# A change to a kernel

A Trainium2 kernel in raw Bass for eight cores. Each change is traced through the code before it is run; then its result is given, and at the end why.

## The inputs

From the reference program:

~~~python
kernel_name = 'mk_recurrent_d1_jaxref_1024_f14e6c'
~~~

The reference program's inputs, by name, type and shape, before any split over the cores:

~~~text
L0_attn_x: float32 [4, 4096, 1024]
L0_attn_Wq: float32 [1024, 1024]
L0_attn_bq: float32 [1024]
L0_attn_Wk: float32 [1024, 1024]
L0_attn_bk: float32 [1024]
L0_attn_Wv: float32 [1024, 1024]
L0_attn_bv: float32 [1024]
L0_attn_Wo: float32 [1024, 1024]
L0_attn_norm_w: float32 [64]
L0_ffn_gate_w: float32 [8, 1024]
L0_ffn_gate_b: float32 [8]
L0_ffn_expert_w: float32 [8, 1024, 1024]
L0_ffn_expert_b: float32 [8, 1024]
~~~

## The kernel

This version passes the check below. Parts that the changes do not touch are left out, as marked.

~~~python
import numpy as np
import ml_dtypes
import concourse.bass as bass
import concourse.mybir as mybir
from concourse.bass_utils import run_bass_kernel_spmd
from contextlib import ExitStack
F32 = mybir.dt.float32
BF16 = mybir.dt.bfloat16
U32 = mybir.dt.uint32
AF = mybir.ActivationFunctionType
ALU = mybir.AluOpType
AX = mybir.AxisListType
BF = ml_dtypes.bfloat16
# ... lines 14 to 22 stand in the diff
def make_cfg(S=4096, D=1024, NH=16, NE=8):
    cfg = dict(S=S, D=D, NH=NH, DH=64, NE=NE)
    cfg["C2"] = NH // 2
    cfg["KI"] = D // 128
    cfg["RC"] = S // 128
# ... lines 28 to 33 left out
def build_program(cfg):
    nc = bass.Bass("TRN2", target_bir_lowering=False)
    S, D, KI, C2, RC = cfg["S"], cfg["D"], cfg["KI"], cfg["C2"], cfg["RC"]
    SO, RCO, NE, NQG = cfg["SO"], cfg["RCO"], cfg["NE"], cfg["NQG"]
    NG = S // 512
    NGO = SO // 512
    NTILE = (2 * SO + 127 * NE) // 128
    dt = nc.dram_tensor
    x_d = dt("x", [S, D], F32, kind="ExternalInput")
    wq_d = dt("wq", [C2, 128, D], F32, kind="ExternalInput")
    wk_d = dt("wk", [C2, 128, D], F32, kind="ExternalInput")
    wv_d = dt("wv", [2, 4, 128, KI * 128], F32, kind="ExternalInput")
    wo_d = dt("wo", [C2, 128, D], F32, kind="ExternalInput")
    we_d = dt("we", [2 * KI, 4, 128, NE * 128], F32, kind="ExternalInput")
# ... lines 48 to 50 left out
    bqT_d = dt("bqT", [128, C2], F32, kind="ExternalInput")
    bkT_d = dt("bkT", [128, C2], F32, kind="ExternalInput")
# ... lines 53 to 61 left out
    s0_d = dt("slots0", [NTILE * 128, 2], U32, kind="ExternalInput")
    qsp_d = dt("qsp", [C2, 128, SO], BF16)
    kv_d = dt("kvsp", [NQG, C2, 128, 4, 512], BF16)
    zsp_d = dt("zsp", [C2, 128, SO], BF16)
    xn_d = dt("xnrows", [SO + 128, D], BF16)
    slot_d = dt("slots", [NTILE * 128, 2], U32)
    y_d = dt("yslots", [NTILE * 128, D], F32)
    out_d = dt("out", [SO, D], F32, kind="ExternalOutput")
    tiles = []
    for g in range(NG):
        tiles += [(g, "K", q) for q in range(4)]
        if g < NGO:
            tiles += [(g, "Q", q) for q in range(4)]
        tiles += [(g, "V", r) for r in range(4)]
    NT = len(tiles)
    n_kq = np.cumsum([t[1] != "V" for t in tiles])
    n_q = np.cumsum([t[1] == "Q" for t in tiles])
    n_v = np.cumsum([t[1] == "V" for t in tiles])
# ... lines 80 to 93 stand in the diff
            shapes.append((n, kn, j // 4 * 2048 + par * 512 + j % 4 * 128,
                           max(0, 128 * p), p >= 0 and par == 0))
# ... lines 96 to 115 stand in the diff
        if k + 1 < NTILE:
            chunks.append(("T", k + 1, 0))
        chunks.append(("H", k, 1))
    NLAST = len(chunks)
    chunks += [("B", rc, half) for rc in range(ROWS_IN) for half in range(2)]
    NBIAS = len(chunks)
    for rc in range(ROWS_IN):
        chunks += [("O", rc, 0), ("O", rc, 1)]
# ... lines 124 to 127 left out
    chunk_no = {ch: c for c, ch in enumerate(chunks)}
    pieces = []
    for c in range(NCH):
        if chunks[c][0] == "B":
            pieces.append((c, 0, 1, True))
        elif chunks[c][0] == "T":
            pieces.append((c, 0, KI, True))
# ... lines 135 to 137 left out
    stage = [(p[0] >= NLAST) + (p[0] >= NBIAS) for p in pieces]
    windows = [(CH_FROM, CH_TO), (B_FROM, B_TO), (O_FROM, O_TO)]
    def plan():
# ... lines 141 to 159 left out
        at = [([], []) for _ in range(NB + LAG // 2)]
# ... lines 161 to 206 left out
        for b in range(NB + LAG // 2):
# ... lines 208 to 236 left out
            if 2 * b >= LAG:
# ... lines 238 to 245 left out
                if b in z_of:
                    by_a = max(act, pe + 0.33) + 0.60
                    by_v = max(dve, pe + 0.33) + 0.69
                    z_end[z_of[b]] = min(by_a, by_v) + 0.1
                    if by_a < by_v:
                        act, z_who[z_of[b]] = by_a, "A"
                    else:
                        dve, z_who[z_of[b]] = by_v, "V"
                fill(b, 1, sorted(free_at(j) for j in range(7))[1])
        assert done == NP
        return (who, slot, z_who, chunk_who, at, held, ch_bank,
# ... lines 257 to 262 left out
    group_of = {c: b for b in range(len(chunk_at))
                for half in chunk_at[b] for c in half}
    assert len(group_of) == NCH
    z_at = {n: b for b, n in z_of.items()}
    first_y = group_of[NLAST - 1] + 1
    NZ = (NQG - 1) * C2
    assert first_y < z_at[NZ] and group_of[NLAST] >= first_y
    silu_at = {}
    for rc in range(ROWS_IN):
        silu_at.setdefault(group_of[chunk_no[("O", rc, 0)]], []).append(rc + 2)
    for rc in range(2):
# ... lines 274 to 279 stand in the diff
                              len(chunk_at) - 1), []).append(rc)
    n_act = np.cumsum([s[5] != "V" for s in steps])
    n_cpy = np.cumsum([0 if s[5] != "V" else 1 + (s[4] and s[3] < 384)
# ... lines 283 to 285 left out
    ended = [c for at in chunk_at for half in at for c in half]
    ch_no = {c: 1 + sum(ch_who[d] == ch_who[c] for d in ended[:i])
             for i, c in enumerate(ended)}
    es = ExitStack()
    sem = lambda name: es.enter_context(nc.semaphore(name))
    with es:
# ... lines 292 to 294 left out
        we = [sbt(f"we{j}", NE * 512, BF16) for j in range(2 * KI)]
        sb2 = sbt("sb2", 33824, BF16)
# ... lines 297 to 301 left out
        st_rs = sbt("st_rs", RC, F32)
        st_nb = sbt("st_nb", RC, F32)
        bqT = sbt("bqT", C2, F32)
        bkT = sbt("bkT", C2, F32)
# ... lines 306 to 326 left out
        wk, wv, wq = we[0:2], we[2:4], we[4:6]
        xnT = [we[6][:, :], we[7][:, :]]
        xbuf = [f32(we[8 + i // 2], 2048 * (i % 2), 1024) for i in range(8)]
        rope = [f32(we[12 + i], 0, 2048) for i in range(2)]
        tb = [f32(we[14 + i], 0, 2048) for i in range(2)]
        xnbf = [sb2[:, 1024 * i:1024 * i + 1024] for i in range(4)]
        sqb = [sb2[:, 4096 + 1024 * i:5120 + 1024 * i] for i in range(3)]
        kst = [sb2[:, 7168 + 1024 * i:8192 + 1024 * i] for i in range(4)]
        vst = [sb2[:, a:a + 2048] for a in (29728, 11264, 31776)]
        vtmp = [f32(sb2, 13312 + 2048 * i, 1024) for i in range(2)]
        lnq = [f32(sb2, 17408 + 1024 * i, 512) for i in range(2)]
        rq = [f32(sb2, 19456 + 1024 * i, 512) for i in range(2)]
        bv_bc = f32(sb2, 21504, D)
        RE = RCO * NE
        L, W, O1, O2, PRE, POS = (
            f32(sb2, 23552 + 2 * RE * i, RE) for i in range(6))
        XE = f32(sb2, 25088, NTILE * NE)
        TE = f32(sb2, 25712, NE * 16)
        TB = f32(sb2, 25968, NE * NE)
        MK = mkp[:, RE - NE:2 * RE - NE]
        M1, M2, R1, R2, DD, EX, DN, P1, P2 = (
# ... lines 348 to 354 stand in the diff
        zst = [sb2[:, 26656 + 512 * i:27168 + 512 * i] for i in range(2)]
        xs = [sb2[:, 27680 + 1024 * i:28704 + 1024 * i] for i in range(2)]
        xsT = [sb2[:, 29728 + 1024 * i:30752 + 1024 * i] for i in range(2)]
        yst = [f32(sb2, 31776, 1024), f32(early, 0, 1024)]
        zero = f32(sb2, 27680, 1024)
        y1 = [f32(we[i // 2], 2048 * (i % 2), 1024) for i in range(12)] * 2
        woT = [we[6 + hp // 4][:, 1024 * (hp % 4):1024 * (hp % 4) + 1024]
               for hp in range(C2)]
        zall = [we[8 + w // 2][:, 2048 * (w % 2):2048 * (w % 2) + 2048]
                for w in range(C2)]
        yo = [f32(we[12 + i // 2], 2048 * (i % 2), 1024) for i in range(4)]
        xc = [f32(we[14 + i // 2], 2048 * (i % 2), 1024) for i in range(4)]
        xnr = [f32(sb2, 27680 + 2048 * i, 1024) for i in range(2)]
# ... lines 368 to 400 left out
        s_vb, s_vm = sem("v_biased"), sem("v_scaled")
        s_kst = [sem(f"kq_stored{i}") for i in range(4)]
# ... lines 403 to 409 left out
        s_kv = [sem(f"ld_kv{i}") for i in range(C2)]
        s_qT = [sem(f"ld_q{i}") for i in range(4)]
        s_sc, s_act, s_cpy, s_own, s_av = (
            sem(n) for n in ("scores", "act_sq", "dve_cp", "dve_sq", "av"))
        s_zc, s_pm = sem("z_copied"), sem("masked")
        s_zout = [sem(f"z_stored{i}") for i in range(2)]
# ... lines 416 to 423 stand in the diff
        s_zr = sem("ld_z")
        s_sil, s_xr, s_rs1, s_rs2 = (
            sem(n) for n in ("silu", "xn_row", "xn_gated", "rest"))
        s_fin = sem("final")
# ... lines 428 to 435 left out
        def last_tile(g):
            return max(n for n in range(NT) if tiles[n][0] == g)
# ... lines 438 to 443 left out
        def load_rope(E, g):
            if g >= 2:
                E.wait_ge(s_rot, 4 * int(n_kq[last_tile(g - 2)]))
# ... lines 447 to 449 left out
                    "j p r -> p j r")).then_inc(s_rope[g % 2], 16)
        def store_xn(E, rc):
# ... lines 452 to 466 stand in the diff
            for i in range(3):
                E.wait_ge(s_vout[i], 16 * ((n_first_v + 2 - i) // 3))
        def wait_projections(E):
            E.wait_ge(s_var, NKQ)
            E.wait_ge(s_gt, 2)
            E.wait_ge(s_rt, RT_END)
            for i in range(4):
                E.wait_ge(s_kst[i], 16 * (NKQ // 4))
                E.wait_ge(s_xno[i], 16 * RCO // 4)
# ... lines 476 to 489 stand in the diff
        def store_rows(E, k):
            for half in range(2):
                wait_chunk(E, chunk_no["H", k, half])
# ... lines 493 to 499 stand in the diff
                return zst[n % 2]
            E.wait_ge(s_mh, 2 * NTILE)
            return zall[w][:, qg * 512:(qg + 1) * 512]
        def wait_pat_free(E, i):
            if i >= NPAT:
                E.wait_ge(s_av, i - NPAT + 1)
            elif i == NPAT - 1:
                E.wait_ge(s_vm, 2 * RC)
        def wait_row_free(E, k):
            if k >= 2:
                E.wait_ge(s_yo[k % 2], 16 * (k // 2))
            elif k == 0:
                E.wait_ge(s_vout[2], 16 * (RC // 2 // 3))
            else:
                E.wait_ge(s_vm, 2 * RC)
        def wait_sum_free(E, rc):
            if rc >= 12:
                E.wait_ge(s_fin, rc - 11)
            else:
                E.wait_ge(s_mh, 2 * NTILE)
        def y1_half(rc, half):
            return y1[rc][:, half * 512:(half + 1) * 512]
        def wait_chunk(E, c):
            if ch_who[c] == "A":
                E.wait_ge(s_ca, ch_no[c])
            else:
                E.wait_ge(s_cv, ch_no[c])
        def wait_bank(E, before):
            if before is None:
# ... lines 529 to 536 left out
        def load_z(E, w):
            for i in range(2):
                E.wait_ge(s_zout[i], 16 * (NZ // 2))
# ... lines 540 to 542 left out
        def load_xc(E, rc):
            if rc >= 4:
                E.wait_ge(s_fin, rc - 3)
            E.dma_start(out=xc[rc % 4], in_=x_d[rc * 128:(rc + 1) * 128, :]
                        ).then_inc(s_xc[rc] if rc < 4 else s_xc[4 + rc % 4],
                                   16)
        def sync_program(E):
# ... lines 550 to 575 left out
            for n in range(NT):
                g, kind, q = tiles[n]
                if kind == "K" and 4 * g + 8 + q < RC:
                    load_x(E, 4 * g + 8 + q)
                if kind != "V":
                    m = int(n_kq[n]) - 1
                    if kind == "K":
# ... lines 583 to 585 left out
                    to = (kv_d[g % NGO, 2 * q:2 * q + 2, :, g // NGO, :]
                          if kind == "K" else
# ... lines 588 to 591 left out
                    ).then_inc(s_kst[m % 4], 16)
                if kind == "V":
                    rc = 4 * g + q
                    if q % 2 == 1:
                        j = rc // 2
                        E.wait_ge(s_vm, 2 * rc + 2)
                        E.dma_start(
                            out=kv_d[g % NGO, :, :, 2 + g // NGO,
                                     j % 2 * 256:j % 2 * 256 + 256].rearrange(
# ... lines 601 to 622 stand in the diff
                        load_rope(E, g + 2)
                    if g == NG - 2 and q == 3:
                        E.wait_ge(s_sca, 16 * 2 * RCO)
                        E.dma_start(
# ... lines 627 to 646 stand in the diff
                for rc in out_at.get(b, []):
                    E.wait_ge(s_fin, rc + 1)
                    E.dma_start(out=out_d[rc * 128:(rc + 1) * 128, :],
                                in_=yo[rc % 4]).then_inc(s_out[rc % 4], 16)
                    if rc + 4 < RCO:
                        load_xc(E, rc + 4)
            for rc in range(ROWS_IN, RCO):
                for half in range(2):
                    E.wait_ge(s_last[half], rc - ROWS_IN + 1)
                    E.dma_start(
                        out=out_d[rc * 128:(rc + 1) * 128,
                                  half * 512:(half + 1) * 512],
                        in_=yo[rc % 4][:, half * 512:(half + 1) * 512]
                    ).then_inc(s_lout[half], 16)
            for i in range(4):
                E.wait_ge(s_out[i], 16 * (ROWS_IN // 4))
            for half in range(2):
                E.wait_ge(s_lout[half], 16 * (RCO - ROWS_IN))
# ... lines 665 to 673 left out
        def pe_slot_free(E, n):
            if n >= 3:
                if tiles[n - 3][1] == "V":
                    E.wait_ge(s_vb, 2 * int(n_v[n - 3]))
                else:
                    E.wait_ge(s_sq, 2 * int(n_kq[n - 3]))
                    E.wait_ge(s_rot, 4 * int(n_kq[n - 3]))
# ... lines 681 to 696 left out
        def pe_var(E, n):
# ... lines 698 to 702 left out
            if kind == "K":
                if q == 0 and g >= 1:
                    E.wait_ge(s_vk, g)
                    E.wait_ge(s_le, min(g, NGO))
# ... lines 707 to 754 left out
        def pe_prefix(E):
            E.wait_ge(s_vk, NGO + 1)
# ... lines 757 to 770 left out
        def pe_gates(E, h):
            if h == 0:
                E.wait_ge(s_xnT, RC)
# ... lines 774 to 779 left out
                                 gd[:, rc * NE:(rc + 1) * NE], ident[:, :])
            mm.then_inc(s_gT, 1)
        def pe_scores(E, i):
# ... lines 783 to 797 stand in the diff
        def pe_av(E, i):
            n, kn, at, off, mask, who = steps[i]
            if who == "A":
                E.wait_ge(s_act, int(n_act[i]))
            elif who == "P":
                E.wait_ge(s_pm, int(n_masked[i]))
            else:
# ... lines 805 to 815 stand in the diff
            mm.then_inc(s_av, 1)
        def pe_bias(E, c):
            rc, half = chunks[c][1:]
# ... lines 819 to 822 left out
        def o_matmul(E, to, rc, half, hp):
            return E.matmul(to, zall[hp][:, rc * 128:(rc + 1) * 128],
                            woT[hp][:, half * 512:half * 512 + 512],
                            start=(hp == 0), stop=(hp == C2 - 1))
        def pe_out(E, c, lo, hi):
            rc, half = chunks[c][1:]
            if lo == 0:
                wait_bank(E, ch_bank[c][1])
                if rc == 0 and half == 0:
                    E.wait_ge(s_wo, 32)
                    E.wait_ge(s_zr, 16 * C2)
# ... lines 834 to 847 left out
        def pe_half(E, c, lo, hi, te):
            kind, k, half = chunks[c]
            at = [E.to_reg(te * 2 + WE_BASE + 8192 * (half * KI + ki))
                  for ki in range(lo, hi)]
            if lo == 0:
                wait_bank(E, ch_bank[c][1])
                wait_chunk(E, chunk_no["T", k, 0])
# ... lines 855 to 860 left out
            if hi == KI:
                mm.then_inc(s_mh, 1)
        def tensor_program(E):
# ... lines 864 to 872 left out
                if n >= 1 and tiles[n - 1][1] != "V":
                    pe_var(E, n - 1)
                if g + 1 < NG:
                    if n + 1 < NT and kind != "V" and tiles[n + 1][1] == "V":
# ... lines 877 to 884 left out
                if tiles[n] == (NGO, "V", 1):
                    pe_prefix(E)
                if tiles[n] == (NG - 1, "K", 1):
                    pe_gates(E, 0)
                if tiles[n] == (NG - 1, "V", 0):
                    pe_gates(E, 1)
            E.wait_ge(s_vb, 2 * RC)
            E.wait_ge(s_sq, 2 * NKQ)
            E.wait_ge(s_rot, 4 * NKQ)
            E.wait_ge(s_vk, NG)
# ... lines 895 to 930 left out
            E.wait_ge(s_zc, NQ - 1)
# ... lines 932 to 937 left out
            E.wait_ge(s_zc, NQ)
            for i in range(3):
                for half in range(2):
                    o_matmul(E, bank(tail_bank(i, half)),
                             ROWS_IN + i, half, C2 - 1).then_inc(s_o, 1)
# ... lines 943 to 948 left out
        def act_rstd(E, g):
            V = mv[:, 8 * (g % 2):8 * (g % 2) + 8].rearrange(
# ... lines 951 to 998 left out
        def act_rq(E, n):
            k = int(n_q[n]) - 1
            E.wait_ge(s_var, int(n_kq[n]))
# ... lines 1002 to 1023 left out
        def act_chunk(E, c):
# ... lines 1025 to 1033 left out
            else:
                E.wait_ge(s_mh, 2 * k + half + 1)
                wait_row_free(E, k)
                E.activation(yst[k % 2][:, half * 512:(half + 1) * 512], p,
                             AF.Copy, scale=gate_of(k)).then_inc(s_ca, 1)
        def act_z(E, n):
# ... lines 1040 to 1046 stand in the diff
            act_rstd(E, 0)
            for r in range(4):
                act_norm(E, r)
# ... lines 1050 to 1053 left out
            for n in range(NT):
# ... lines 1055 to 1059 left out
                if g + 1 < NG:
                    if kind == "K" and q == (3 if g == 0 else 0):
                        act_rstd(E, g + 1)
                    if kind == "K" and q == 3 and g == 0:
                        for r in range(4):
                            act_norm(E, 4 + r)
                    if kind == "K" and q >= 1 and g >= 1:
# ... lines 1067 to 1073 left out
                if tiles[n] == (1, "K", 0):
                    E.wait_ge(s_z0, 1)
                    E.dma_start(out=xn_d[SO:SO + 128, :],
                                in_=sb2[:, 27680:28704]).then_inc(s_az, 16)
                if tiles[n] == (NGO, "V", 0):
                    E.wait_ge(s_rt, RT_DD)
                    E.activation(EX, DD, AF.Exp).then_inc(s_ge, 1)
                if tiles[n] == (NG - 1, "K", 2):
                    act_gates(E, 0)
                if tiles[n] == (NG - 1, "V", 1):
# ... lines 1084 to 1114 left out
        def dve_nb(E, g):
            V = mv[:, 8 * (g % 2):8 * (g % 2) + 8].rearrange(
                "p (r t) -> p r t", t=2)
            E.wait_ge(s_rs, g + 1)
            E.scalar_tensor_tensor(st_nb[:, 4 * g:4 * g + 4], V[:, :, 0],
                                   -1.0, st_rs[:, 4 * g:4 * g + 4],
                                   ALU.mult, ALU.mult).then_inc(s_nb, 1)
        def dve_rot(E, n):
# ... lines 1123 to 1132 left out
            for j in range(4):
# ... lines 1134 to 1136 left out
                E.scalar_tensor_tensor(
# ... lines 1138 to 1141 left out
                    ALU.add, ALU.mult).then_inc(s_rot, 1)
        def dve_rk2(E, g):
            n = [i for i in range(NT) if tiles[i] == (g, "K", 3)][0]
            E.wait_ge(s_var, int(n_kq[n]))
            E.tensor_scalar(vk[:, :], p6[:, 0:64], 1.0 / 64, EPS_RMS,
                            ALU.mult, ALU.add).then_inc(s_vk, 1)
            E.wait_ge(s_vk, g + 1)
            if g >= 2:
                E.wait_ge(s_vm, 8 * (g - 1))
# ... lines 1151 to 1159 left out
        def dve_q(E, n):
            m, k = int(n_kq[n]) - 1, int(n_q[n]) - 1
            E.wait_ge(s_rq, k + 1)
            if m >= 4:
                E.wait_ge(s_kst[m % 4], 16 * (m // 4))
            for eo in range(2):
                E.wait_ge(s_add, 2 * m + eo + 1)
                E.tensor_tensor(kst[m % 4][:, eo * 512:(eo + 1) * 512],
                                tb[m % 2][:, 512 * eo:512 * eo + 512],
                                rq[k % 2], ALU.mult).then_inc(s_qm, 1)
        def dve_v(E, n):
# ... lines 1171 to 1174 left out
            if rc >= 2:
                E.wait_ge(s_vm, 2 * (rc - 1))
            for half in range(2):
                E.wait_ge(s_pj, 2 * n + half + 1)
                E.tensor_tensor(vtmp[rc % 2][:, half * 512:(half + 1) * 512],
                                ptri[n % 3][:, half * 512:(half + 1) * 512],
                                bv_bc[:, half * 512:(half + 1) * 512],
                                ALU.add).then_inc(s_vb, 1)
        def dve_logits(E, g):
            E.wait_ge(s_lg, g + 1)
            E.tensor_tensor(
# ... lines 1186 to 1188 left out
                gb_bc[:, :].rearrange("p e -> p () e").broadcast_to(
                    [128, 4, NE]), ALU.add).then_inc(s_le, 1)
# ... lines 1191 to 1200 left out
        def dve_route_first(E):
            E.wait_ge(s_le, NGO)
# ... lines 1203 to 1227 left out
        def dve_route_both(E):
# ... lines 1229 to 1235 left out
            E.tensor_tensor(MK, O1, O2, ALU.add).then_inc(s_rt, 1)
        def dve_route_gates(E):
            E.wait_ge(s_ge, 1)
            E.tensor_single_scalar(DN, EX, 1.0, ALU.add).then_inc(s_rt, 1)
# ... lines 1240 to 1244 left out
            E.tensor_tensor(by_e(W), by_e(O1), over_e(g12[:, 0:RCO], RCO),
                            ALU.mult).then_inc(s_rt, 1)
            E.wait_ge(s_rt, 17)
            E.tensor_tensor(by_e(POS), by_e(O2),
                            over_e(g12[:, RCO:2 * RCO], RCO),
                            ALU.mult).then_inc(s_rt, 1)
            E.wait_ge(s_rt, 18)
            E.tensor_tensor(gd[:, :], W, POS, ALU.add).then_inc(s_rt, 1)
# ... lines 1253 to 1265 left out
        def dve_route_places(E):
# ... lines 1267 to 1272 left out
            E.tensor_tensor(TEND, TS, TL, ALU.add).then_inc(s_rt, 1)
# ... lines 1274 to 1277 left out
            E.tensor_tensor(W, O1, POS, ALU.mult).then_inc(s_rt, 1)
# ... lines 1279 to 1281 left out
            E.tensor_tensor(W, O2, POS, ALU.mult).then_inc(s_rt, 1)
# ... lines 1283 to 1290 left out
        def dve_route_tiles(E):
# ... lines 1292 to 1298 left out
            E.tensor_scalar(tex[:, :], TX, NE - 1.0, 512.0,
                            ALU.min, ALU.mult).then_inc(s_rt, 1)
        def dve_step(E, i):
# ... lines 1302 to 1305 left out
            S = pair(i, off)
            E.wait_ge(s_sc, i + 1)
            wait_pat_free(E, i)
            if mask:
                E.wait_ge(s_mk, 16)
                E.tensor_tensor(
                    P[:, :, 0:128], S[:, :, 0:128],
                    masks[:, :].rearrange("p q -> p () q").broadcast_to(
                        [128, 2, 128]), ALU.mult).then_inc(s_cpy, 1)
# ... lines 1315 to 1320 left out
            E.tensor_tensor(P, P, P, ALU.mult).then_inc(s_own, 1)
        def dve_z(E, n):
            E.wait_ge(s_av, end[n])
            E.tensor_copy(z_place(E, n), pz[:, :]).then_inc(s_zc, 1)
        def dve_chunk(E, c):
# ... lines 1326 to 1334 left out
            elif kind == "O":
# ... lines 1336 to 1339 left out
                E.tensor_tensor(yo[k % 4][:, half * 512:(half + 1) * 512], p,
                                y1[k][:, half * 512:(half + 1) * 512],
                                ALU.mult).then_inc(s_cv, 1)
            else:
                E.wait_ge(s_mh, 2 * k + half + 1)
                wait_row_free(E, k)
# ... lines 1346 to 1351 stand in the diff
            E.wait_ge(s_o, i + 1)
            E.wait_ge(s_sil, rc + 1)
            E.wait_ge(s_out[rc % 4], 16 * (ROWS_IN // 4))
            E.tensor_tensor(
                to, bank(tail_bank(rc - ROWS_IN, half)),
                y1[rc][:, half * 512:(half + 1) * 512], ALU.mult
            ).then_inc(s_te, 1)
            if half == 1:
                E.wait_ge(s_te, i + 1)
                E.wait_ge(s_rs2, rc + 1)
                E.tensor_tensor(to, to, xc[rc % 4][:, 512:1024], ALU.add
                                ).then_inc(s_last[1], 1)
        def vector_program(E):
# ... lines 1365 to 1373 left out
            for n in range(NT):
# ... lines 1375 to 1381 left out
                if n >= 1 and tiles[n - 1][1:] == ("K", 3):
# ... lines 1383 to 1387 left out
                if (g + 1 < NG and kind == "K"
                        and q == (3 if g == 0 else 0)):
                    dve_nb(E, g + 1)
                if g < NGO and kind == "V" and q == 3:
                    dve_logits(E, g)
                if tiles[n] == (NGO, "K", 1):
                    dve_route_first(E)
                if tiles[n] == (NGO, "K", 2):
                    dve_route_second(E)
                if tiles[n] == (NGO, "K", 3):
                    dve_route_both(E)
                if tiles[n] == (NGO, "V", 2):
                    dve_route_gates(E)
                if tiles[n] == (NGO, "V", 3):
                    dve_route_counts(E)
                if tiles[n] == (NGO + 1, "K", 0):
                    dve_route_places(E)
                if tiles[n] == (NGO + 1, "K", 1):
                    dve_route_tiles(E)
            for b in range(len(chunk_at)):
                if b < NB:
# ... lines 1409 to 1413 left out
                if b in z_of and z_who[z_of[b]] == "V":
                    dve_z(E, z_of[b])
# ... lines 1416 to 1421 stand in the diff
        def cast_block(E, j):
            E.dma_start(out=we[j][:, :].rearrange("p (s c) -> p s c", s=4),
                        in_=we_d[j].rearrange("s p c -> p s c")
                        ).then_inc(s_we, 16)
        def pool_mask(E, i):
            off, mask, who = steps[i][3:6]
            if who == "P":
# ... lines 1429 to 1431 left out
                E.tensor_tensor(
                    P, P, masks[:, :].rearrange("p q -> p () q").broadcast_to(
                        [128, 2, 128]), ALU.mult).then_inc(s_pm, 1)
# ... lines 1435 to 1440 left out
                    ap=sidx[:, 2 * k:2 * k + 1], axis=0)
            ).then_inc(s_xg[k % 2], 16)
# ... lines 1443 to 1449 stand in the diff
            E.indirect_dma_start(
# ... lines 1451 to 1479 stand in the diff
                    out=wk[q // 2][:, q % 2 * 2048:q % 2 * 2048 + 2048].rearrange(
                        "p (c o) -> p c o", c=2),
                    in_=wk_d[2 * q:2 * q + 2].rearrange("c p o -> p c o")
# ... lines 1483 to 1500 left out
            for n in range(NT):
                g, kind, q = tiles[n]
                if kind == "V":
# ... lines 1504 to 1508 left out
                    for half in range(2):
                        E.wait_ge(s_vb, 2 * rc + half + 1)
                        E.tensor_tensor(
# ... lines 1512 to 1520 left out
                            ALU.mult).then_inc(s_vm, 1)
                else:
                    m = int(n_kq[n]) - 1
                    T = [tb[m % 2][:, 512 * j:512 * j + 512]
                         for j in range(4)]
                    if kind == "K" and m >= 4:
                        E.wait_ge(s_kst[m % 4], 16 * (m // 4))
                    for eo in range(2):
                        E.wait_ge(s_rot, 4 * m + 3 + eo)
                        to = (kst[m % 4][:, eo * 512:(eo + 1) * 512]
                              if kind == "K" else T[eo])
                        E.tensor_tensor(to, T[eo], T[2 + eo],
                                        ALU.add).then_inc(s_add, 1)
                if g in (NGO + 1, NGO + 2) and (kind, q) >= ("K", 1):
# ... lines 1535 to 1543 left out
                            in_=tokid[:, 2 * i:2 * i + 2],
                            in_offset=None).then_inc(s_sca, 16)
                    sent = min(sent + 3, 2 * RCO)
# ... lines 1547 to 1557 stand in the diff
            E.wait_ge(s_sid, 16)
            E.wait_ge(s_az, 16)
            for i in range(4):
# ... lines 1561 to 1568 stand in the diff
                    pool_mask(E, 2 * b + 1)
                if b in cast_at:
                    E.wait_ge(s_sc, 2 * b)
                    if cast_at[b] == 5:
                        E.wait_ge(s_av, end[1])
                    cast_block(E, cast_at[b])
                for c in sum(chunk_at[b - 1], []) if b >= 1 else []:
                    if chunks[c][0] == "T" and chunks[c][1] + 2 < NTILE:
                        gather_rows(E, chunks[c][1] + 2)
                if b == first_y:
                    E.wait_ge(s_mh, 2 * NTILE)
                    for i in range(2):
                        E.dma_start(
                            out=we[6 + i][:, :].rearrange(
                                "p (c o) -> p c o", c=4),
                            in_=wo_d[4 * i:4 * i + 4].rearrange(
                                "c p o -> p c o")).then_inc(s_wo, 16)
                    for w in range(C2):
                        load_z(E, w)
# ... lines 1588 to 1609 stand in the diff
                E.tensor_tensor(yo[rc % 4][:, 0:512], yo[rc % 4][:, 0:512],
                                xc[rc % 4][:, 0:512], ALU.add
                                ).then_inc(s_last[0], 1)
# ... lines 1613 to 1619 left out
def _perm_blocks(cfg, parity):
    RC = cfg["RC"]
    own = list(range(parity, RC, 2))
    return own + [(b - 1) % RC for b in own]
def _rope_tables(cfg, perm):
    S, DH = cfg["S"], 64
# ... lines 1626 to 1635 left out
def _consts(cfg, parity):
# ... lines 1637 to 1644 left out
    NE = cfg["NE"]
# ... lines 1646 to 1660 left out
def _core_inputs(cfg, core, ins):
    S, D, KI, C2 = cfg["S"], cfg["D"], cfg["KI"], cfg["C2"]
    NE = cfg["NE"]
# ... lines 1664 to 1688 left out
    we = np.ascontiguousarray(
# ... lines 1690 to 1714 left out
def _assemble(cfg, outs):
    S, D = cfg["S"], cfg["D"]
# ... lines 1717 to 1732 left out
~~~

## The check

Each version is built for the chip and then run in the instruction-level simulator with its race detector on. The run must end, and the outputs must be finite and agree with the reference within bounds. A version can fail by a data race, a semaphore race, a deadlock, NaN or inf, wrong values, a read of memory that it has not written, or a refusal by the build. The simulator fills memory that was never written with NaN and refuses most reads of bytes that still belong to an earlier tile.

## Change 1, to the kernel above

~~~diff
--- before.py
+++ after.py
@@ -14,9 +14,9 @@
 EPS_LN = 1e-5
 EPS_RMS = float(np.finfo(np.float32).eps)
 WE_BASE = 16512
-CH_FROM, CH_TO = 64, 204
-B_FROM, B_TO = 206, 224
-O_FROM, O_TO = 222, 316
+CH_FROM, CH_TO = 88, 206
+B_FROM, B_TO = 208, 222
+O_FROM, O_TO = 234, 316
 ROWS_IN = 12
 T_COST, MM_COST, PAIR_FIXED, PAIR_COL = 0.58, 0.2275, 0.055, 0.000417
 RT_DD, RT_MK, RT_GD, RT_PRE, RT_IDX, RT_END = 12, 13, 19, 21, 34, 37
@@ -80,14 +80,17 @@
     NKQ = int(n_kq[-1])
     n_qs = [int(n_q[n]) if tiles[n][1] == "Q" else 0
             for n in range(NT) if tiles[n][1] != "V"]
-    n_first_kq = int(max(n_kq[n] for n in range(NT) if tiles[n][0] == NGO))
-    n_first_v = 2 * NGO + 2
+    n_first_kq = int(max(n_kq[n] for n in range(NT)
+                         if tiles[n][0] == NGO + 1))
+    n_first_v = 2 * NGO + 4
     last_q = max(n for n in range(NT) if tiles[n][1] == "Q")
     last_k = max(n for n in range(NT) if tiles[n][1] == "K")
     NQ = C2 * NQG
+    units = ([(qg, w) for w in range(C2) for qg in range(2)]
+             + [(2, w) for w in range(C2)] + [(3, w) for w in range(C2)])
     shapes = []
     for n in range(NQ):
-        qg = n // C2
+        qg = units[n][0]
         for kn in range(8 * (qg + 1)):
             j, par = kn // 2, kn % 2
             p = j - 4 * qg
@@ -96,20 +99,20 @@
     NST = len(shapes)
     NB = NST // 2
     LAG, NPAT = 6, 8
-    steps_in = [8 * (n // C2 + 1) for n in range(NQ)]
+    steps_in = [8 * (qg + 1) for qg, w in units]
     first = [sum(steps_in[:n]) for n in range(NQ)]
     end = [first[n] + steps_in[n] for n in range(NQ)]
     start_of = {first[n] // 2: n for n in range(NQ)}
     z_of = {(end[n] - 1 + LAG) // 2: n for n in range(NQ)}
-    kv_base = [0, 2048, 0, 2048, 4096, 6144, 8192, 10240,
-               12288, 0, 4096, 8192, 12288, 0, 4096, 8192,
-               *[0, 8192] * 8]
-    def kv_after(n):
-        size = 2048 * (n // C2 + 1)
-        return max([m for m in range(2, n)
-                    if kv_base[m] < kv_base[n] + size and
-                    kv_base[n] < kv_base[m] + 2048 * (m // C2 + 1)],
-                   default=None)
+    load_of = [n // 2 if n < 2 * C2 else n - C2 for n in range(NQ)]
+    NL = 3 * C2
+    kv_groups = [2 + ld // C2 for ld in range(NL)]
+    kv_base = [0, 0, 4096, 8192, 12288, 0, 4096, 8192, *[0, 8192] * 8]
+    def kv_after(ld):
+        before = [m for m in range(1, ld)
+                  if kv_base[m] < kv_base[ld] + 2048 * kv_groups[ld] and
+                  kv_base[ld] < kv_base[m] + 2048 * kv_groups[m]]
+        return max(n for n in range(NQ) if load_of[n] == max(before))
     chunks = [("T", 0, 0)]
     for k in range(NTILE):
         chunks.append(("H", k, 0))
@@ -274,6 +277,15 @@
         silu_at.setdefault(group_of[NBIAS] - 1, []).insert(rc, rc)
     silu_at.setdefault(group_of[NCH - 1] + 1, []).extend(
         range(ROWS_IN + 2, RCO))
+    xn_at, final_at = {}, {}
+    for rc in range(2):
+        xn_at.setdefault(group_of[NBIAS] - 2, []).append(rc)
+    for rc in range(ROWS_IN):
+        b = group_of[chunk_no[("O", rc, 1)]]
+        xn_at.setdefault(min(b + 1, NB + 2), []).append(rc + 2)
+        final_at.setdefault(min(b + 2, NB + 2), []).append(rc)
+    for rc in range(ROWS_IN + 2, RCO):
+        xn_at.setdefault(NB + 2, []).append(rc)
     out_at = {}
     for rc in range(ROWS_IN):
         out_at.setdefault(min(group_of[chunk_no[("O", rc, 1)]] + 4,
@@ -348,7 +360,7 @@
             f32(sb2, 26224 + 2 * RCO * i, RCO) for i in range(9))
         CNT, TL, TS, TEND = (f32(sb2, 26512 + 16 * i, NE) for i in range(4))
         TX = f32(sb2, 26576, NTILE)
-        kv = [we[5] if n < 2 else sb2 for n in range(NQ)]
+        kv = [we[5] if ld == 0 else sb2 for ld in range(NL)]
         qT = [sb2[:, 17408 + 512 * i:17920 + 512 * i] for i in range(4)]
         pat = [sb2[:, a:a + 1024]
                for a in (*range(19456, 26624, 1024), 16384)]
@@ -416,8 +428,8 @@
         s_xg = [sem(f"ld_xs{i}") for i in range(2)]
         s_mt, s_mh = sem("xs_turned"), sem("half_tile")
         s_mb, s_mo = sem("bias_tile"), sem("o_half")
-        s_g1 = [sem(f"ld_first{i}") for i in range(4)]
-        s_g2 = [sem(f"ld_second{i}") for i in range(4)]
+        s_g1 = [sem(f"ld_first{i}") for i in range(12)]
+        s_g2 = [sem(f"ld_second{i}") for i in range(12)]
         s_ca, s_cv = sem("chunk_out_act"), sem("chunk_out_dve")
         s_yo = [sem(f"y_stored{i}") for i in range(2)]
         s_xc = [sem(f"ld_xc{i}") for i in range(8)]
@@ -452,15 +464,15 @@
             E.wait_ge(s_xn, rc + 1)
             E.dma_start(out=xn_d[rc * 128:(rc + 1) * 128, :],
                         in_=xnbf[rc % 4]).then_inc(s_xno[rc % 4], 16)
-        def load_kv(E, n):
-            qg, w = divmod(n, C2)
-            if n >= 9:
-                E.wait_ge(s_av, end[kv_after(n)])
+        def load_kv(E, ld):
+            if ld > C2 // 2:
+                E.wait_ge(s_av, end[kv_after(ld)])
+            n = kv_groups[ld]
             E.dma_start(
-                out=kv[n][:, kv_base[n]:kv_base[n] + 2048 * (qg + 1)]
-                .rearrange("p (g c) -> p g c", g=qg + 1),
-                in_=kv_d[0:qg + 1, w].rearrange("g p c r -> p g (c r)")
-            ).then_inc(s_kv[n % C2], 16)
+                out=kv[ld][:, kv_base[ld]:kv_base[ld] + 2048 * n]
+                .rearrange("p (g c) -> p g c", g=n),
+                in_=kv_d[0:n, ld % C2].rearrange("g p c r -> p g (c r)")
+            ).then_inc(s_kv[ld % C2], 16)
         def wait_first_stores(E):
             for i in range(4):
                 E.wait_ge(s_kst[i], 16 * (n_first_kq // 4))
@@ -476,14 +488,14 @@
             for i in range(3):
                 E.wait_ge(s_vout[i], 16 * ((RC // 2 + 2 - i) // 3))
         def load_q(E, n):
-            qg, w = divmod(n, C2)
+            qg, w = units[n]
             if n >= 4:
                 E.wait_ge(s_sc, end[n - 4])
             E.dma_start(out=qT[n % 4],
                         in_=qsp_d[w, :, qg * 512:(qg + 1) * 512]
                         ).then_inc(s_qT[n % 4], 16)
         def store_z(E, n):
-            qg, w = divmod(n, C2)
+            qg, w = units[n]
             E.wait_ge(s_zc, n + 1)
             E.dma_start(out=zsp_d[w, :, qg * 512:(qg + 1) * 512],
                         in_=zst[n % 2]).then_inc(s_zout[n % 2], 16)
@@ -493,7 +505,7 @@
             E.dma_start(out=y_d[k * 128:(k + 1) * 128, :], in_=yst[k % 2]
                         ).then_inc(s_yo[k % 2], 16)
         def z_place(E, n):
-            qg, w = divmod(n, C2)
+            qg, w = units[n]
             if n < NZ:
                 if n >= 2:
                     E.wait_ge(s_zout[n % 2], 16 * (n // 2))
@@ -601,22 +613,17 @@
                                 "w p c -> p w c"),
                             in_=vst[j % 3].rearrange("p (w c) -> p w c", w=C2)
                         ).then_inc(s_vout[j % 3], 16)
-                    if g == NG - 2 and q == 0:
+                    if g == NG - 1 and q == 0:
                         wait_first_stores(E)
-                        for n in range(2):
-                            load_q(E, n)
-                            load_kv(E, n)
-                        for n in range(2, 4):
+                        load_kv(E, 0)
+                        for n in range(4):
                             load_q(E, n)
                     if g == NG - 1 and q == 1:
                         E.wait_ge(s_tr, RC)
+                        load_kv(E, 1)
                         E.wait_ge(s_var, NKQ)
-                        for n in range(2, 5):
-                            load_kv(E, n)
-                        for i in range(4):
-                            E.wait_ge(s_kst[i], 16 * (NKQ // 4))
-                        load_kv(E, 5)
-                        load_kv(E, 6)
+                        E.wait_ge(s_kst[0], 16 * (NKQ // 4))
+                        load_kv(E, 2)
                     if g + 1 < NGO:
                         store_xn(E, 4 * g + 4 + q)
                     if q == 3 and g + 2 < NG:
@@ -627,20 +634,23 @@
                             out=sidx[:, :].rearrange("p (k o) -> p k o", o=2),
                             in_=slot_d.rearrange("(k p) o -> p k o", p=128)
                         ).then_inc(s_sid, 16)
+            for i in range(1, 4):
+                E.wait_ge(s_kst[i], 16 * (NKQ // 4))
             E.wait_ge(s_vout[1], 16 * (RC // 2 // 3))
-            load_kv(E, 7)
+            load_kv(E, 3)
             wait_projections(E)
-            load_kv(E, 8)
+            E.wait_ge(s_vm, 2 * RC)
+            load_kv(E, 4)
             for b in range(len(chunk_at)):
-                for n in range(9, NQ):
-                    if z_at[kv_after(n)] + 1 == b:
-                        load_kv(E, n)
+                if b - 1 in z_of and z_of[b - 1] < NZ:
+                    store_z(E, z_of[b - 1])
                 if b - 1 in start_of and start_of[b - 1] >= 1:
                     n = start_of[b - 1]
                     if n + 3 < NQ:
                         load_q(E, n + 3)
-                if b - 1 in z_of and z_of[b - 1] < NZ:
-                    store_z(E, z_of[b - 1])
+                for ld in range(C2 // 2 + 1, NL):
+                    if z_at[kv_after(ld)] + 1 == b:
+                        load_kv(E, ld)
                 for c in sum(chunk_at[b - 1], []) if b >= 1 else []:
                     if chunks[c][0] == "H" and chunks[c][2] == 1:
                         store_rows(E, chunks[c][1])
@@ -783,15 +793,16 @@
             n, kn, at, off, mask, who = steps[i]
             if kn == 0:
                 E.wait_ge(s_qT[n % 4], 16 * (n // 4 + 1))
-                E.wait_ge(s_kv[n % C2], 16 * (n // C2 + 1))
+                ld = load_of[n]
+                E.wait_ge(s_kv[ld % C2], 16 * (ld // C2 + 1))
             wait_bank(E, slot[i][1])
             if slot[i][2] != slot[i][1]:
                 wait_bank(E, slot[i][2])
-            at += kv_base[n]
+            at += kv_base[load_of[n]]
             for u in range(2):
                 mm = E.matmul(
                     bank(slot[i][0] + u)[:, off:512],
-                    kv[n][64 * u:64 * u + 64, at:at + 128],
+                    kv[load_of[n]][64 * u:64 * u + 64, at:at + 128],
                     qT[n % 4][64 * u:64 * u + 64, off:512],
                     start=True, stop=True, tile_position=(64 * u, 0))
             mm.then_inc(s_sc, 1)
@@ -805,11 +816,11 @@
                 E.wait_ge(s_own, int(n_own_sq[i]))
             if kn == 0 and n >= 1:
                 E.wait_ge(s_zc, n)
-            at += kv_base[n] + 1024
+            at += kv_base[load_of[n]] + 1024
             for u in range(2):
                 mm = E.matmul(
                     pz[64 * u:64 * u + 64, off:512],
-                    kv[n][:, at + u * 64:at + u * 64 + 64],
+                    kv[load_of[n]][:, at + u * 64:at + u * 64 + 64],
                     pat[i % NPAT][:, u * 512 + off:(u + 1) * 512],
                     start=(kn == 0), stop=(i == end[n] - 1),
                     tile_position=(0, 64 * u), skip_group_check=True)
@@ -1040,7 +1051,7 @@
             E.wait_ge(s_av, end[n])
             E.copy(z_place(E, n), pz[:, :]).then_inc(s_zc, 1)
         def act_silu(E, rc):
-            E.wait_ge(s_g2[rc % 4], 16 * (rc // 4 + 1))
+            E.wait_ge(s_g2[rc % 12], 16 * (rc // 12 + 1))
             E.activation(y1[rc], y1[rc], AF.Silu).then_inc(s_sil, 1)
         def scalar_program(E):
             E.wait_ge(s_set, 5)
@@ -1346,6 +1357,23 @@
                 E.tensor_single_scalar(
                     yst[k % 2][:, half * 512:(half + 1) * 512], p,
                     gate_of(k), ALU.mult).then_inc(s_cv, 1)
+        def dve_xn_row(E, rc):
+            if rc < 4:
+                E.wait_ge(s_xc[rc], 16)
+            else:
+                E.wait_ge(s_xc[4 + rc % 4], 16 * (rc // 4))
+            if rc >= 2:
+                E.wait_ge(s_rs2, rc - 1)
+            else:
+                E.wait_ge(s_mh, 2 * NTILE)
+            E.tensor_scalar(xnr[rc % 2], xc[rc % 4], st_rs[:, rc:rc + 1],
+                            st_nb[:, rc:rc + 1], ALU.mult, ALU.add
+                            ).then_inc(s_xr, 1)
+        def dve_final(E, rc):
+            wait_chunk(E, chunk_no["O", rc, 1])
+            E.wait_ge(s_rs2, rc + 1)
+            E.tensor_tensor(yo[rc % 4], yo[rc % 4], xc[rc % 4], ALU.add
+                            ).then_inc(s_fin, 1)
         def dve_last_rows(E, rc, half):
             i = 2 * (rc - ROWS_IN) + half
             to = yo[rc % 4][:, half * 512:(half + 1) * 512]
@@ -1416,6 +1444,10 @@
                 for c in chunk_at[b][1]:
                     if ch_who[c] == "V":
                         dve_chunk(E, c)
+                for rc in xn_at.get(b, []):
+                    dve_xn_row(E, rc)
+                for rc in final_at.get(b, []):
+                    dve_final(E, rc)
             for rc in range(ROWS_IN, RCO):
                 for half in range(2):
                     dve_last_rows(E, rc, half)
@@ -1443,7 +1475,7 @@
         def gather_sum(E, rc, second):
             s, i = ((s_g1, rc), (s_g2, RCO + rc))[second]
             if second:
-                E.wait_ge(s_g1[rc % 4], 16 * (rc // 4 + 1))
+                E.wait_ge(s_g1[rc % 12], 16 * (rc // 12 + 1))
             else:
                 for half in range(2):
                     wait_chunk(E, chunk_no["B", rc, half])
@@ -1451,29 +1483,14 @@
                 out=y1[rc], out_offset=None, in_=y_d[:, :],
                 in_offset=bass.IndirectOffsetOnAxis(
                     ap=idx[:, i:i + 1], axis=0),
-                compute_op=ALU.add).then_inc(s[rc % 4], 16)
+                compute_op=ALU.add).then_inc(s[rc % 12], 16)
         def pool_rest(E, rc):
             t, x = xnr[rc % 2], xc[rc % 4]
-            if rc < 4:
-                E.wait_ge(s_xc[rc], 16)
-            else:
-                E.wait_ge(s_xc[4 + rc % 4], 16 * (rc // 4))
-            if rc >= 2:
-                E.wait_ge(s_rs2, rc - 1)
-            else:
-                E.wait_ge(s_mh, 2 * NTILE)
-            E.tensor_scalar(t, x, st_rs[:, rc:rc + 1], st_nb[:, rc:rc + 1],
-                            ALU.mult, ALU.add).then_inc(s_xr, 1)
             E.wait_ge(s_xr, rc + 1)
             E.wait_ge(s_sil, rc + 1)
             E.tensor_tensor(t, t, y1[rc], ALU.mult).then_inc(s_rs1, 1)
             E.wait_ge(s_rs1, rc + 1)
             E.tensor_tensor(x, x, t, ALU.add).then_inc(s_rs2, 1)
-        def pool_final(E, rc):
-            wait_chunk(E, chunk_no["O", rc, 1])
-            E.wait_ge(s_rs2, rc + 1)
-            E.tensor_tensor(yo[rc % 4], yo[rc % 4], xc[rc % 4], ALU.add
-                            ).then_inc(s_fin, 1)
         def gpsimd_program(E):
             for q in range(4):
                 E.dma_start(
@@ -1547,11 +1564,9 @@
                 if tiles[n] == (NGO, "K", 1):
                     E.wait_ge(s_pj, 2 * last_q + 2)
                     cast_block(E, 4)
-                if g == NG - 1 and (kind, q) in (("K", 1), ("K", 3),
-                                                 ("V", 1)):
+                if tiles[n] in ((NG - 2, "K", 3), (NG - 1, "K", 0)):
                     E.wait_ge(s_xn, RC)
-                    cast_block(E, {("K", 1): 8, ("K", 3): 9, ("V", 1): 10}
-                               [(kind, q)])
+                    cast_block(E, 8 if g == NG - 2 else 9)
             E.wait_ge(s_pj, 2 * NT)
             E.wait_ge(s_rot, 4 * NKQ)
             E.wait_ge(s_add, 2 * NKQ)
@@ -1561,8 +1576,8 @@
                 E.wait_ge(s_xno[i], 16 * RCO // 4)
             gather_rows(E, 0)
             gather_rows(E, 1)
-            cast_at = {2 + 3 * i: j for i, j in enumerate(
-                (11, 6, 12, 13, 14, 15, 0, 1, 2, 3, 7, 5))}
+            cast_at = {2 + 6 * i: j for i, j in enumerate(
+                (10, 11, 6, 12, 13, 14, 15, 0, 1, 2, 3, 7, 5))}
             for b in range(len(chunk_at)):
                 if b < NB:
                     pool_mask(E, 2 * b)
@@ -1588,22 +1603,18 @@
                     for i in range(2):
                         E.wait_ge(s_yo[i], 16 * ((NTILE + 1 - i) // 2))
                     for rc in range(4):
-                        gather_sum(E, rc, False)
-                    for rc in range(4):
                         load_xc(E, rc)
-                    gather_sum(E, 0, True)
-                    gather_sum(E, 1, True)
-            pool_rest(E, 0)
-            for rc in range(ROWS_IN):
-                gather_sum(E, rc + 4, False)
-                gather_sum(E, rc + 2, True)
-                pool_rest(E, rc + 1)
-                pool_final(E, rc)
-            for rc in range(ROWS_IN, RCO):
-                if rc + 2 < RCO:
+                    for rc in range(ROWS_IN + 6):
+                        if rc < ROWS_IN:
+                            gather_sum(E, rc, False)
+                        if rc >= 6:
+                            gather_sum(E, rc - 6, True)
+            for rc in range(RCO):
+                pool_rest(E, rc)
+                if 8 <= rc < ROWS_IN:
+                    gather_sum(E, rc + 4, False)
+                if 10 <= rc < ROWS_IN + 2:
                     gather_sum(E, rc + 2, True)
-                if rc + 1 < RCO:
-                    pool_rest(E, rc + 1)
             for rc in range(ROWS_IN, RCO):
                 E.wait_ge(s_te, 2 * (rc - ROWS_IN) + 1)
                 E.wait_ge(s_rs2, rc + 1)
~~~

### Trace

1. Hunks, in order.
- Windows: CH 88–206, B 208–222, O 234–316.
- `n_first_kq`, `n_first_v`: one more group; `units` gives a new order of the 32 units.
- `steps_in`, `load_of`, `NL`, `kv_groups`, `kv_base`, `kv_after`: K/V loads shared between units, in `sb2` and `we[5]`.
- `xn_at`, `final_at`: new DVE schedule.
- `kv` indexed by load; `s_g1`, `s_g2` grow from 4 to 12 each.
- `load_kv`, `load_q`, `store_z`, `z_place`: new indices.
- Sync: early loads moved, per-b order changed.
- `pe_scores`, `pe_av`: `load_of`, `kv_base[load_of[n]]`.
- `act_silu`, `gather_sum`: index `% 12`.
- `dve_xn_row`, `dve_final` added; Pool loses both operations.
- Pool: casts 8 and 9 earlier, other casts every 6 groups; twelve row sums gathered in the `first_y` block; new tail.

2. Units. With C2=8, NQG=4: n=0..15 are (0,0),(1,0),(0,1),(1,1)…; n=16..23 are qg 2; n=24..31 are qg 3. `steps_in` totals 64+128+192+256=640, so NB=320. `load_of` gives n//2 up to 7, then 8..23; NL=24. `kv_base` has 8+16=24 entries. For n=1, `at` reaches group 1, and load 0 holds two groups. The index closes.

3. K/V regions. Load 0: `we[5]` 0–4096, its full width. Loads 1–4: `sb2` 0, 4096, 8192, 12288, each 4096 wide. Loads 8..15 are 6144 wide at 0 or 8192; 16..23 are 8192 wide, ending at 16384, where `pat[7]` starts. `kv_after(5)`: before=[1], n=3. `kv_after(8)`: overlaps 1,2,5,6, so load 6, n=13. `kv_after(9)`: overlaps 3,4,7, so load 7, n=15, which also covers load 4 (n=8,9). `kv_after(16)`: load 14, n=22. `E.wait_ge(s_av, end[kv_after(ld)])` orders each overwrite behind the last reader.

4. Could a `s_kv` wait be met by another load? `s_kv[0]` gets load 0, then load 8, which is issued after av of n=13; both n=0 and n=1 have waited for 16 by then. No two loads of one semaphore are in flight.

5. Does load 0 read stored data? It needs groups 0,1,4,5. `n_first_kq` = 32+8 = 40, so each `s_kst` reaches 160; `n_first_v`=12 gives (12+2-i)//3 = 4 for each `s_vout`. Buffer reuse waits for the previous store on the same semaphore (`E.wait_ge(s_kst[m % 4], 16 * (m // 4))`), so the count names the first ten stores. The Q tiles fall in the first 32, so `qsp` is written too, and `wq` in `we[5]` is out of use.

6. What did the early `sb2` regions hold?
- Load 1, 0–4096: `xnbf`; `s_tr` at 32 precedes it.
- Load 2, 4096–8192: `sqb` and `kst[0]`; `s_var` NKQ and `s_kst[0]` at 192.
- Load 3, 8192–12288: `kst[1..3]` and half of `vst[1]`; `s_kst[1..3]` and `s_vout[1]` at 80, which is j=1,4,7,10,13, all of them.
- Load 4, 12288–16384: rest of `vst[1]`, and `vtmp`; the added `E.wait_ge(s_vm, 2 * RC)` covers Pool's last read.

7. z and q. `NZ`=24 and n<24 holds exactly qg 0..2; zst slots alternate and `load_z` waits for 12 stores each. n≥24 writes `zall[w]` at 1536. `load_q(n+3)` waits `s_sc` at end[n-1], the last reader of that slot. z_at[23]=194, z_at[24]=(416-1+6)//2=210; the printed assertion needs `first_y` below 210, and CH_TO=206 fits.

8. Casts. 4, 8 and 9 in the projection loop, plus 13 afterwards: 16 as before (4+12). The last is at b=2+72=74, before 88. Cast 5 waits `s_av` end[1], the last reader of load 0. Cast 8 at (6,K,3) waits `s_xn` 32: can ACT get there? Rows of group 7 are normalised from (6,K,1) onward; Pool has already done its adds for (6,K,3), and no wait on a later Pool action is printed on that path. Some ACT lines are left out.

9. `first_y` block on Pool. It now waits for B chunks up to row 11, through about b=222. Could PE need a Pool mask meanwhile? Masked steps of n=25 are 440..446, b=220..223; av of 440 is at b=223 because LAG=6, after the B window. For n=24 they are 408..414, b=204..207. The passing kernel ran its `pool_final` only after Pool's b loop, while O chunks reuse `yo` from row 4 on, which needs `s_fin`. That works only if no late step is marked "P", so Pool runs through the late loop. The assignment itself is left out.

10. Row sums. y1[0..11] are twelve distinct buffers; `gather_sum(rc, True)` waits `s_g1[rc]` at 16, so the two accumulates are ordered as the Trainium skill's DMA page requires (wait on the completion semaphore before another access of the same bytes). Row 12 returns to `s_g1[0]` with a wait of 32, issued after `pool_rest(8)`; `s_g2[0]` is reused after `pool_rest(10)`, long after silu 0 consumed it.

11. DVE rows. `dve_xn_row(rc)` writes `xnr[rc % 2]` after `s_rs2` ≥ rc-1, meaning `pool_rest(rc-2)` is complete. Rows 0 and 1 wait `s_mh` 78, which frees `xs` and `xsT`. `pool_rest` waits `s_xr` before changing t and x. `st_nb` was written by DVE; its ordering passes through ACT's normalisation, PE and `s_mh`. The operands are fp32 in SBUF with [P,1] scalars, legal for VectorE.

12. `dve_final(rc)` waits for O half 1 on DVE's own counter, so half 0 is covered, and for `s_rs2` rc+1. `pool_rest(rc)` needs `xn_row(rc)`, issued at O(rc-2)+1, and silu rc, at O(rc-2). No cycle for middle rows: with O spacing near 7 groups, row 6 loads after final 2 (O2+2), sync at O2+4, needed at O4+1.

13. End. O(11,1) falls near 315, so final 11 near 317–318, sync's load of xc row 15 near 320, and `xn_row(15)` at 322. Final 11 comes before it in DVE order, though at b=322 itself xn precedes final. `silu(15)` on ACT at the group after the last chunk needs `pool_rest(13)`, hence `xn_row(13)` at O(11,1)+1; DVE's steps there need scores whose banks come from earlier groups.

14. Late B chunks. `wait_sum_free(12)` waits `s_fin` ≥ 1, now raised by DVE. If DVE met B 12 before final 0, it would block itself. The placement of B 12..15 is left out. ACT's silu 12 at O10 needed B 14 in the old Pool order, so those chunks come by O9; that also satisfies `pool_rest(9)` behind B 12. The early side is not shown, but a chunk right after O0 would have stalled the old pipeline too.

15. `s_g1` and `s_g2` add 16 semaphores; the Trainium skill gives 256, and the total cannot be formed from the print.

16. Weighing: memory regions, counts and semaphores all close. The riskiest new access is `dve_xn_row` into `xnr`, reading `xc`, closed by `E.wait_ge(s_rs2, rc - 1)` and the `s_xr` wait. What remains is a possible deadlock from DVE's new `s_fin` duty against the late B chunks, or a planner assertion, neither shown by the printed lines. The forecast is a pass.

Verdict before the run: it passes the check (chance of passing: 75 in 100).

### Result

The version passed the check.

## Why change 1 passed

A near version failed with a semaphore race:

~~~text
SemaphoreRace: Pool (I-15012) waits for semaphore $201 ld_first0 >= 16, which can be met by Pool (I-14987) (incremented it to 16) and also by Pool (I-15003) (incremented it to 32): on hardware the wait may pass after either.
~~~

From that version to this one:

~~~diff
--- before.py
+++ after.py
@@ -429,6 +429,6 @@
         s_mt, s_mh = sem("xs_turned"), sem("half_tile")
         s_mb, s_mo = sem("bias_tile"), sem("o_half")
-        s_g1 = [sem(f"ld_first{i}") for i in range(4)]
-        s_g2 = [sem(f"ld_second{i}") for i in range(4)]
+        s_g1 = [sem(f"ld_first{i}") for i in range(12)]
+        s_g2 = [sem(f"ld_second{i}") for i in range(12)]
         s_ca, s_cv = sem("chunk_out_act"), sem("chunk_out_dve")
         s_yo = [sem(f"y_stored{i}") for i in range(2)]
@@ -1052,5 +1052,5 @@
             E.copy(z_place(E, n), pz[:, :]).then_inc(s_zc, 1)
         def act_silu(E, rc):
-            E.wait_ge(s_g2[rc % 4], 16 * (rc // 4 + 1))
+            E.wait_ge(s_g2[rc % 12], 16 * (rc // 12 + 1))
             E.activation(y1[rc], y1[rc], AF.Silu).then_inc(s_sil, 1)
         def scalar_program(E):
@@ -1476,5 +1476,5 @@
             s, i = ((s_g1, rc), (s_g2, RCO + rc))[second]
             if second:
-                E.wait_ge(s_g1[rc % 4], 16 * (rc // 4 + 1))
+                E.wait_ge(s_g1[rc % 12], 16 * (rc // 12 + 1))
             else:
                 for half in range(2):
@@ -1484,5 +1484,5 @@
                 in_offset=bass.IndirectOffsetOnAxis(
                     ap=idx[:, i:i + 1], axis=0),
-                compute_op=ALU.add).then_inc(s[rc % 4], 16)
+                compute_op=ALU.add).then_inc(s[rc % 12], 16)
         def pool_rest(E, rc):
             t, x = xnr[rc % 2], xc[rc % 4]
~~~

The easiest place to break was the new `first_y` block. Pool issues `gather_sum(0, False)` to `gather_sum(6, False)` before `gather_sum(0, True)` waits for row 0's first sum. With four semaphores, rows 0 and 4 both add 16 to `ld_first0`, so `>= 16` can be met by row 4's DMA. The message says this: the wait I-15012 can be met by I-14987 or I-15003. They bring `ld_first0` to 16 and to 32, so by `rc % 4` and the order of issue they are the first sums of rows 0 and 4.

With `s_g1[rc % 12]`, rows 0 to 11 each have their own semaphore. Row 12 reuses number 0, but its first gather follows `pool_rest(8)` on Pool, after row 0's wait. `s_g2[0]` is reused after `pool_rest(10)`, whose `E.wait_ge(s_sil, rc + 1)` proves that silu 0 has passed its wait.

In the earlier passing kernel, four semaphores sufficed for these Pool waits: row 4's first gather came after the second gather of row 0.

The deciding rule is the message's, and the Trainium skill's DMA page agrees: two DMAs in flight on one semaphore can meet each other's wait when it counts only one of them, so slots whose DMAs are in flight together, each with a wait that counts only its own, need separate semaphores.

The trace in hindsight. The forecast was right. Step 10 decided it, through twelve distinct buffers and a wait of 16 per row, though it never asked why four semaphores would fail, and step 16 ranked `dve_xn_row` as riskier. A false step: step 10 has "a wait of 32, issued after `pool_rest(8)`"; only row 12's first gather comes there, and the wait for 32 is in `gather_sum(12, True)`, after `pool_rest(10)`. Steps 8, 9, 12 and 14 rest on left-out lines: ACT's loop, the "P" assignment, the O chunks' engine, the late B chunks. Step 9's inference reaches only groups after row 4's O chunk, not the masks it lists. Step 14's "by O9" claims more than its premise gives: silu 12 at O10 shows only that B 14 comes no later than O10's group. The pass settles the doubts about deadlock, planner assertions and the semaphore total for the simulator; a chip was not run.

To carry over. When a change issues more DMAs ahead of the waits on a rotating set of semaphores, check that the set is at least as large as the number issued before the first wait with no order between their increments, and that each reuse is ordered after the earlier wait or after the increments that this wait counts.
